# A change to a kernel

A Trainium2 kernel in raw Bass. Each change is traced through the code before it is run; then its result is given, and at the end why.

## The inputs

From the reference program:

~~~python
kernel_name = 'mk_flamingo_gated_d1_seqx_r8_d2ca86'
~~~

The reference program's inputs, by name, type and shape:

~~~text
x: float32 [2, 256, 256]
ctx_2048: float32 [2, 512, 256]
mask_BxS2_bk0: bool [2, 512]
g_xattn: float32 [1]
g_ffn: float32 [1]
L0_ffn_router_w: float32 [16, 256]
L0_ffn_router_bias: float32 [16]
L0_ffn_Wu: float32 [16, 256, 128]
L0_ffn_Wg: float32 [16, 256, 128]
L0_ffn_Wd: float32 [16, 128, 256]
L0_ffn_Su: float32 [1, 256, 256]
L0_ffn_Sg: float32 [1, 256, 256]
L0_ffn_Sd: float32 [1, 256, 256]
~~~

## The kernel

This version passes the check below. Lines that stand in the diff are not repeated here, as marked.

~~~python
from contextlib import ExitStack
import concourse.bass as bass
from concourse import mybir
F32 = mybir.dt.float32
F32R = mybir.dt.float32r
BF16 = mybir.dt.bfloat16
ALU = mybir.AluOpType
ACT = mybir.ActivationFunctionType
AX = mybir.AxisListType
# ... lines 10 to 15 stand in the diff
    E, _, F = Wu.shape
    NK = D // P
    NT = B * S // P
    TB = S // P
    NM = M // P
    NS = Su.shape[2] // F
# ... lines 22 to 29 stand in the diff
    with ExitStack() as stack:
        def sb(name, shape, dt=F32):
            return stack.enter_context(nc.sbuf_tensor(name, shape, dt))
        def sem(name):
            return stack.enter_context(nc.semaphore(name))
# ... lines 35 to 40 stand in the diff
        ones_row = sb("ones_row", [P, P], BF16)
        neg_half = sb("neg_half", [P, NT])
        rank = sb("rank", [P, E])
        x_sb = sb("x_sb", [P, NT, D])
# ... lines 45 to 51 stand in the diff
        valid = sb("valid", [P, B])
        stats = sb("stats", [P, NT, 6])
        mean_var = sb("mean_var", [P, NT, 2])
        var_eps = sb("var_eps", [P, NT])
        rstd = sb("rstd", [P, NT])
        xn = sb("xn", [P, NT, D])
        xT_hi = sb("xT_hi", [P, B, NK, S], F32R)
        xT_lo = sb("xT_lo", [P, B, NK, S], F32R)
        ctxT_hi = sb("ctxT_hi", [P, B * NK, M], F32R)
# ... lines 61 to 68 stand in the diff
        tanh_g = sb("tanh_g", [P, 2])
        gate_valid = sb("gate_valid", [P, B])
# ... lines 71 to 77 stand in the diff
        rstd2 = sb("rstd2", [P, NT])
# ... lines 79 to 86 stand in the diff
        at_max = sb("at_max", [P, NT, E])
        first = sb("first", [P, NT, E])
        second = sb("second", [P, NT, E])
        top = sb("top", [P, NT])
        top_rank = sb("top_rank", [P, NT])
        logit_max = sb("logit_max", [P, NT])
        centred = sb("centred", [P, NT, E])
        expd = sb("expd", [P, NT, E])
        total = sb("total", [P, NT])
        inv_total = sb("inv_total", [P, NT])
        comb = sb("comb", [P, NT, NE])
        wug_hi = sb("wug_hi", [P, 2, WUG], F32R)
        wug_lo = sb("wug_lo", [P, 2, WUG], F32R)
        wd_hi = sb("wd_hi", [P, 2, D], F32R)
        wd_lo = sb("wd_lo", [P, 2, D], F32R)
        silu = sb("silu", [P, 2, NT * P])
# ... lines 103 to 117 stand in the diff
        rstd_ready = sem("rstd_ready")
        xn_ready = sem("xn_ready")
        turned = sem("turned")
# ... lines 121 to 133 stand in the diff
        u_done, g_done, y_done = sem("u_done"), sem("g_done"), sem("y_done")
        silu_done, mul_done = sem("silu_done"), sem("mul_done")
        h_hi_done, h_lo_done = sem("h_hi_done"), sem("h_lo_done")
# ... lines 137 to 162 stand in the diff
                for n, w in enumerate((Su, Sg)):
                    sp.dma_start(w_raw[:, j, n * NK * F:(n + 1) * NK * F].rearrange("p (k f) -> p k f", k=NK),
                                 w[0, :, cols].rearrange("(k p) f -> p k f", p=P)).then_inc(w_landed[j % 2], 16)
                sp.dma_start(w_raw[:, j, WUG:WW], Sd[0, cols, :]).then_inc(w_landed[j % 2], 16)
            with sp.Fori(0, E // 2) as i:
                for par in range(2):
                    e = 2 * i + par
                    sp.wait_ge(w_landed[par], 48 * i + 48)
                    for n, w in enumerate((Wu, Wg)):
                        sp.dma_start(
                            w_raw[:, bass.ds(e + NS, 1), n * NK * F:(n + 1) * NK * F].rearrange(
                                "p o (k f) -> p (o k) f", k=NK),
                            w[bass.ds(e, 1), :, :].rearrange("o (k p) f -> p (o k) f", p=P),
                        ).then_inc(w_landed[par], 16)
# ... lines 177 to 207 stand in the diff
                pool.wait_ge(wug_hi_done, e + 1)
                pool.tensor_tensor(wug_lo[:, par, :], w_raw[:, bass.ds(e, 1), 0:WUG],
                                   wug_hi[:, par, :].bitcast(F32), ALU.subtract).then_inc(wug_lo_done, 1)
            def wd_low(e, par):
                pool.wait_ge(wd_hi_done, e + 1)
                pool.tensor_tensor(wd_lo[:, par, :], w_raw[:, bass.ds(e, 1), WUG:WW],
                                   wd_hi[:, par, :].bitcast(F32), ALU.subtract).then_inc(wd_lo_done, 1)
# ... lines 215 to 224 stand in the diff
            step(0, 0)
            with pool.Fori(0, (NE - 4) // 2) as i:
                step(2 * i + 1, 1)
                step(2 * i + 2, 0)
            step(NE - 3, 1)
# ... lines 230 to 270 stand in the diff
                    act.wait_ge(g_done, after)
                act.copy(wug_hi[:, par, :], w_raw[:, bass.ds(e, 1), 0:WUG]).then_inc(wug_hi_done, 1)
            def wd_high(e, par, after):
# ... lines 274 to 284 stand in the diff
                act.wait_ge(u_done, e + 1)
                act.activation(silu[:, par, :], view(U_BANK[par]), ACT.Silu).then_inc(silu_done, 1)
                if more == 2:
                    wug_high(e + 2, par, e + 1, landed)
                act.wait_ge(mul_done, e + 1)
                act.copy(h_hi[:, par, :], h[:, par, :]).then_inc(h_hi_done, 1)
                if more >= 1:
                    wd_high(e + 1, 1 - par, None if lead else e)
            step(0, 0, 96, lead=True)
            with act.Fori(0, (NE - 4) // 2) as i:
                step(2 * i + 1, 1, 48 * i + 96)
                step(2 * i + 2, 0, 48 * i + 144)
            step(NE - 3, 1, 48 * (NE // 2))
            step(NE - 2, 0, more=1)
            step(NE - 1, 1, more=0)
        @block.vector
        def _(dve):
            steps = [0]
            def link(ins):
# ... lines 304 to 387 stand in the diff
                link(dve.tensor_tensor(at_max[:], at_max[:], per_expert(rank[:]), ALU.mult))
# ... lines 389 to 394 stand in the diff
                                              op1=ALU.add))
                best(second[:], rest[:])
                link(dve.tensor_tensor(first[:], first[:], second[:], ALU.add))
                dve.wait_ge(expd_ready, 1)
                link(dve.tensor_reduce(total[:], expd[:], AX.X, ALU.add))
                link(dve.reciprocal(inv_total[:], total[:]))
                link(dve.tensor_tensor(expd[:], expd[:], per_token(inv_total[:]), ALU.mult))
# ... lines 402 to 408 stand in the diff
                dve.tensor_tensor(h[:, par, :], silu[:, par, :], view(G_BANK[par]), ALU.mult).then_inc(mul_done, 1)
            def h_low(e, par):
# ... lines 411 to 449 stand in the diff
            def turn_ctx(b, k):
                for m in range(NM):
                    ins = pe.transpose(bank[2 + 2 * b + k][:, m * P:(m + 1) * P],
                                       ctx_sb[:, NM * b + m, k * P:(k + 1) * P], ident[:])
                ins.then_inc(turned, 1)
            def turn_rows(b, rows, dst):
                for k in range(NK):
                    for t in range(TB):
# ... lines 458 to 487 stand in the diff
                    ins = pe.transpose(bank[PT_BANK[t]][:, m * P:(m + 1) * P], probs[:, t, m * P:(m + 1) * P],
# ... lines 489 to 545 stand in the diff
                down(2 * i + 2, 0)
                up_gate(2 * i + 4, 0)
                down(2 * i + 3, 1)
            up_gate(NE - 1, 1)
            down(NE - 2, 0)
            down(NE - 1, 1)
_INS = ["x", "ctx_2048", "mask_BxS2_bk0", "g_xattn", "g_ffn", "L0_ffn_router_w", "L0_ffn_router_bias", "L0_ffn_Wu",
        "L0_ffn_Wg", "L0_ffn_Wd", "L0_ffn_Su", "L0_ffn_Sg", "L0_ffn_Sd"]
def kernel(**inputs):
    import numpy as np
    import concourse.bacc as bacc
    from concourse.bass_utils import run_bass_kernel_spmd
    nc = bacc.Bacc("TRN2", target_bir_lowering=False, num_devices=1)
    arrays, args = {}, []
    for name in _INS:
        a = np.ascontiguousarray(inputs[name])
        arrays[f"in_{name}"] = a
        args.append(nc.dram_tensor(f"in_{name}", a.shape, mybir.dt.from_np(a.dtype), kind="ExternalInput").ap())
    out = nc.dram_tensor("out", arrays["in_x"].shape, F32, kind="ExternalOutput").ap()
    flamingo_block(nc, *args, out)
    r = run_bass_kernel_spmd(nc, [arrays], core_ids=[0])
    return r.results[0]["out"]
~~~

## The check

Each version is built for the chip and then run in the instruction-level simulator with its race detector on. The run must end, and the outputs must be finite and agree with the reference within bounds. A version can fail by a data race, a semaphore race, a deadlock, NaN or inf, wrong values, a read of memory that it has not written, or a refusal by the build. The simulator fills memory that was never written with NaN and refuses most reads of bytes that still belong to an earlier tile.

## Change 1, to the kernel above

~~~diff
--- before.py
+++ after.py
@@ -10,6 +10,7 @@
 P = 128
 MASKED = -1e30
 EPS = 1e-5
+WARM = 32
 def flamingo_block(nc, x, ctx_mem, mask, g_xattn, g_ffn, router_w, router_b, Wu, Wg, Wd, Su, Sg, Sd, out):
     B, S, D = x.shape
     M = ctx_mem.shape[1]
@@ -22,8 +23,8 @@
     NE = NS + E
     WUG = 2 * NK * F
     WW = WUG + D
-    SCALE = float(D) ** -0.5
     assert NK == 2 and TB == 2 and F == P and NS == 2 and B == 2
+    assert D & (D - 1) == 0 and D.bit_length() % 2 == 1
     x_v = x.rearrange("b (t p) d -> b p t d", p=P)
     out_v = out.rearrange("b (t p) d -> (b t) p d", p=P)
     ctx_v = ctx_mem.rearrange("b (m p) d -> b p m d", p=P)
@@ -35,6 +36,9 @@
         bank = [stack.enter_context(nc.psum_tensor(f"bank{i}", [P, 512], F32)) for i in range(8)]
         SCORE_BANK = [6, 7, 0, 1]
         PT_BANK = [2, 3, 4, 5]
+        READ_BANK = [6, 7, 2, 3]
+        F_BANK = [4, 5]
+        LOGIT_BANK, TURNED_LOGIT_BANK = 4, 5
         U_BANK, G_BANK = [0, 1], [6, 7]
         Y_BANK = [[2, 3], [4, 5]]
         ident = sb("ident", [P, P])
@@ -45,7 +49,7 @@
         ctx_sb = sb("ctx_sb", [P, B * NM, D])
         mask_sb = sb("mask_sb", [P, B, M], mybir.dt.uint8)
         gates = sb("gates", [P, 2])
-        rw_sb = sb("rw_sb", [E, D])
+        rw_sb = sb("rw_sb", [P, D])
         rb_sb = sb("rb_sb", [P, E])
         w_raw = sb("w_raw", [P, NE, WW])
         mask_bias = sb("mask_bias", [P, B, M], BF16)
@@ -61,8 +65,7 @@
         ctxT_lo = sb("ctxT_lo", [P, B * NK, M], F32R)
         ctx_hi = sb("ctx_hi", [P, B * NM, D], F32R)
         ctx_lo = sb("ctx_lo", [P, B * NM, D], F32R)
-        row_max = sb("row_max", [P, NT])
-        exp_bias = sb("exp_bias", [P, NT])
+        neg_max = sb("neg_max", [P, NT])
         probs = sb("probs", [P, NT, M])
         row_sum = sb("row_sum", [P, NT])
         inv_sum = sb("inv_sum", [P, NT])
@@ -71,7 +74,7 @@
         coef = sb("coef", [P, NT])
         pT_hi = sb("pT_hi", [P, NT, NM, P], F32R)
         pT_lo = sb("pT_lo", [P, NT, NM, P], F32R)
-        x1 = sb("x1", [P, NT, D])
+        acc = sb("acc", [P, NT, D])
         stats2 = sb("stats2", [P, NT, 6])
         mean_var2 = sb("mean_var2", [P, NT, 2])
         var_eps2 = sb("var_eps2", [P, NT])
@@ -79,8 +82,9 @@
         xn2 = sb("xn2", [P, NT, D])
         fT_hi = sb("fT_hi", [P, B, NK, S], F32R)
         fT_lo = sb("fT_lo", [P, B, NK, S], F32R)
-        rwT_hi = sb("rwT_hi", [P, NK, E], F32R)
-        rwT_lo = sb("rwT_lo", [P, NK, E], F32R)
+        rwT_hi = sb("rwT_hi", [P, NK, P], F32R)
+        rwT_lo = sb("rwT_lo", [P, NK, P], F32R)
+        logitsT = sb("logitsT", [E, NT * P])
         logits = sb("logits", [P, NT, E])
         biased = sb("biased", [P, NT, E])
         rest = sb("rest", [P, NT, E])
@@ -103,15 +107,16 @@
         h = sb("h", [P, 2, NT * P])
         h_hi = sb("h_hi", [P, 2, NT * P], F32R)
         h_lo = sb("h_lo", [P, 2, NT * P], F32R)
-        acc = sb("acc", [P, NT, D])
-        result = sb("result", [P, NT, D])
         x_landed = [sem(f"x_landed{b}") for b in range(B)]
         ctx_landed = [sem(f"ctx_landed{b}") for b in range(B)]
-        small_landed = sem("small_landed")
+        mask_landed = sem("mask_landed")
+        gates_landed = sem("gates_landed")
+        router_landed = sem("router_landed")
         w_landed = [sem(f"w_landed{p}") for p in range(2)]
         out_stored = sem("out_stored")
         pool_step = sem("pool_step")
-        consts_ready = sem("consts_ready")
+        ident_ready, ones_ready, rank_ready = sem("ident_ready"), sem("ones_ready"), sem("rank_ready")
+        rw_cleared = sem("rw_cleared")
         mask_ready = sem("mask_ready")
         dve_step = sem("dve_step")
         var_ready = sem("var_ready")
@@ -121,13 +126,13 @@
         hi_ready = sem("hi_ready")
         lo_ready = sem("lo_ready")
         ctx_split = sem("ctx_split")
-        ctx_hi_ready = sem("ctx_hi_ready")
+        ctx_high = sem("ctx_high")
         scores_ready = sem("scores_ready")
-        bias_ready = sem("bias_ready")
+        max_ready = sem("max_ready")
         probs_ready = sem("probs_ready")
         tanh_ready = sem("tanh_ready")
         read_ready = sem("read_ready")
-        x1_ready = sem("x1_ready")
+        xn2_ready = sem("xn2_ready")
         logits_ready = sem("logits_ready")
         centred_ready = sem("centred_ready")
         expd_ready = sem("expd_ready")
@@ -137,26 +142,38 @@
         wug_hi_done, wug_lo_done = sem("wug_hi_done"), sem("wug_lo_done")
         wd_hi_done, wd_lo_done = sem("wd_hi_done"), sem("wd_lo_done")
         acc_done = sem("acc_done")
-        result_ready = sem("result_ready")
+        last_y = sem("last_y")
+        last_sum = sem("last_sum")
+        logits_turned = sem("logits_turned")
+        logitsT_ready = sem("logitsT_ready")
         def view(i, n=512):
             return bank[i][:, 0:n]
-        splits = [(view(2 + k), ctxT_hi[:, k, :], ctxT_lo[:, k, :]) for k in range(NK)]
-        splits += [(view(6, NK * E), rwT_hi[:].rearrange("p k e -> p (k e)"), rwT_lo[:].rearrange("p k e -> p (k e)"))]
-        splits += [(view(b), xT_hi[:, b].rearrange("p k s -> p (k s)"), xT_lo[:, b].rearrange("p k s -> p (k s)"))
-                   for b in range(B)]
-        splits += [(view(4 + k), ctxT_hi[:, NK + k, :], ctxT_lo[:, NK + k, :]) for k in range(NK)]
-        FIRST_PT = len(splits)
-        splits += [(view(PT_BANK[t]), pT_hi[:, t].rearrange("p m s -> p (m s)"),
-                    pT_lo[:, t].rearrange("p m s -> p (m s)")) for t in range(NT)]
-        FIRST_F = len(splits)
-        splits += [(view(2 + b), fT_hi[:, b].rearrange("p k s -> p (k s)"), fT_lo[:, b].rearrange("p k s -> p (k s)"))
-                   for b in range(B)]
+        def flat(v):
+            return v.rearrange("p a s -> p (a s)")
+        splits, SPLIT = [], {}
+        def split(name, src, hi, lo):
+            SPLIT[name] = len(splits)
+            splits.append((src, hi, lo))
+        for k in range(NK):
+            split(f"ctx0{k}", view(2 + k), ctxT_hi[:, k, :], ctxT_lo[:, k, :])
+        split("x0", view(0), flat(xT_hi[:, 0]), flat(xT_lo[:, 0]))
+        split("x1", view(1), flat(xT_hi[:, 1]), flat(xT_lo[:, 1]))
+        for k in range(NK):
+            split(f"ctx1{k}", view(4 + k), ctxT_hi[:, NK + k, :], ctxT_lo[:, NK + k, :])
+        for name in ("p0", "p1", "p2", "f0", "p3", "router", "f1"):
+            n = int(name[1]) if name != "router" else 0
+            if name[0] == "p":
+                split(name, view(PT_BANK[n]), flat(pT_hi[:, n]), flat(pT_lo[:, n]))
+            elif name[0] == "f":
+                split(name, view(F_BANK[n]), flat(fT_hi[:, n]), flat(fT_lo[:, n]))
+            else:
+                split(name, view(1, NK * P), flat(rwT_hi[:]), flat(rwT_lo[:]))
         block = stack.enter_context(nc.Block())
         @block.sync
         def _(sp):
             sp.dma_start(x_sb[:, 0:TB, :], x_v[0]).then_inc(x_landed[0], 16)
+            sp.dma_start(x_sb[:, TB:NT, :], x_v[1]).then_inc(x_landed[1], 16)
             sp.dma_start(ctx_sb[:, 0:NM, :], ctx_v[0]).then_inc(ctx_landed[0], 16)
-            sp.dma_start(x_sb[:, TB:NT, :], x_v[1]).then_inc(x_landed[1], 16)
             sp.dma_start(ctx_sb[:, NM:2 * NM, :], ctx_v[1]).then_inc(ctx_landed[1], 16)
             for j in range(NS):
                 cols = slice(j * F, (j + 1) * F)
@@ -177,31 +194,33 @@
                     sp.dma_start(w_raw[:, bass.ds(e + NS, 1), WUG:WW],
                                  Wd[bass.ds(e, 1), :, :].rearrange("o p d -> p o d")).then_inc(w_landed[par], 16)
             for t in range(NT):
-                sp.wait_ge(result_ready, t + 1)
-                sp.dma_start(out_v[t], result[:, t, :]).then_inc(out_stored, 16)
+                sp.wait_ge(last_sum, t + 1)
+                sp.dma_start(out_v[t], acc[:, t, :]).then_inc(out_stored, 16)
             sp.wait_ge(out_stored, 16 * NT)
         @block.gpsimd
         def _(pool):
+            pool.memset(ones_row[:], 1.0).then_inc(pool_step, 1)
+            pool.wait_ge(pool_step, 1)
+            pool.affine_select(out=ones_row[:], in_=ones_row[:], compare_op=ALU.is_equal, fill=0.0, base=0,
+                               pattern=[[0, P]], channel_multiplier=1).then_inc(ones_ready, 1)
             pool.memset(ident[:], 1.0).then_inc(pool_step, 1)
-            pool.wait_ge(pool_step, 1)
+            pool.wait_ge(pool_step, 2)
             pool.affine_select(out=ident[:], in_=ident[:], compare_op=ALU.is_equal, fill=0.0, base=0,
-                               pattern=[[-1, P]], channel_multiplier=1).then_inc(consts_ready, 1)
-            pool.memset(neg_half[:], -0.5).then_inc(consts_ready, 1)
-            pool.memset(ones_row[:], 1.0).then_inc(pool_step, 1)
-            pool.wait_ge(pool_step, 2)
-            pool.affine_select(out=ones_row[:], in_=ones_row[:], compare_op=ALU.is_equal, fill=0.0, base=0,
-                               pattern=[[0, P]], channel_multiplier=1).then_inc(consts_ready, 1)
+                               pattern=[[-1, P]], channel_multiplier=1).then_inc(ident_ready, 1)
+            pool.memset(neg_half[:], -0.5).then_inc(pool_step, 1)
+            pool.memset(rw_sb[:], 0.0).then_inc(rw_cleared, 1)
             pool.iota(rank[:], pattern=[[-1, E]], base=E, channel_multiplier=0,
-                      allow_small_or_imprecise_dtypes=True).then_inc(consts_ready, 1)
-            pool.memset(acc[:], 0.0).then_inc(acc_done, 1)
-            pool.memset(comb[:], 1.0).then_inc(consts_ready, 1)
+                      allow_small_or_imprecise_dtypes=True).then_inc(rank_ready, 1)
+            pool.wait_ge(pool_step, 3)
             for b in range(B):
                 pool.wait_ge(var_ready, b + 1)
                 pool.tensor_tensor(rstd[:, TB * b:TB * b + TB], var_eps[:, TB * b:TB * b + TB],
                                    neg_half[:, TB * b:TB * b + TB], ALU.pow).then_inc(rstd_ready, 1)
             for b in range(B):
                 rows = slice(NM * b, NM * b + NM)
-                pool.wait_ge(ctx_hi_ready, b + 1)
+                pool.wait_ge(ctx_landed[b], 16)
+                pool.tensor_copy(ctx_hi[:, rows, :], ctx_sb[:, rows, :]).then_inc(ctx_high, 1)
+                pool.wait_ge(ctx_high, b + 1)
                 pool.tensor_tensor(ctx_lo[:, rows, :], ctx_sb[:, rows, :], ctx_hi[:, rows, :].bitcast(F32),
                                    ALU.subtract).then_inc(ctx_split, 1)
             def wug_low(e, par):
@@ -215,10 +234,10 @@
             wug_low(0, 0)
             wug_low(1, 1)
             wd_low(0, 0)
-            for t in range(NT):
-                pool.wait_ge(var_ready, B + t + 1)
-                pool.tensor_tensor(rstd2[:, t:t + 1], var_eps2[:, t:t + 1], neg_half[:, t:t + 1],
-                                   ALU.pow).then_inc(rstd_ready, 1)
+            for b in range(B):
+                pool.wait_ge(var_ready, B + b + 1)
+                pool.tensor_tensor(rstd2[:, TB * b:TB * b + TB], var_eps2[:, TB * b:TB * b + TB],
+                                   neg_half[:, TB * b:TB * b + TB], ALU.pow).then_inc(rstd_ready, 1)
             def step(e, par):
                 wug_low(e + 2, par)
                 wd_low(e + 1, 1 - par)
@@ -230,41 +249,21 @@
             wd_low(NE - 1, 1)
         @block.scalar
         def _(act):
-            act.dma_start(gates[:, 0:1], g_xattn.rearrange("(o n) -> o n", o=1).broadcast_to([P, 1])).then_inc(small_landed, 16)
-            act.dma_start(gates[:, 1:2], g_ffn.rearrange("(o n) -> o n", o=1).broadcast_to([P, 1])).then_inc(small_landed, 16)
             act.dma_start(mask_sb[:].rearrange("p b m -> p (b m)"),
-                          mask.rearrange("(o b) m -> o (b m)", o=1).broadcast_to([P, B * M])).then_inc(small_landed, 16)
-            act.dma_start(rb_sb[:], router_b.rearrange("(o n) -> o n", o=1).broadcast_to([P, E])).then_inc(small_landed, 16)
-            act.dma_start(rw_sb[:], router_w).then_inc(small_landed, 16)
-            def high(n):
-                src, hi, _ = splits[n]
-                act.wait_ge(turned, n + 1)
+                          mask.rearrange("(o b) m -> o (b m)", o=1).broadcast_to([P, B * M])).then_inc(mask_landed, 16)
+            act.dma_start(gates[:, 0:1], g_xattn.rearrange("(o n) -> o n", o=1).broadcast_to([P, 1])).then_inc(gates_landed, 16)
+            act.dma_start(gates[:, 1:2], g_ffn.rearrange("(o n) -> o n", o=1).broadcast_to([P, 1])).then_inc(gates_landed, 16)
+            act.dma_start(rb_sb[:], router_b.rearrange("(o n) -> o n", o=1).broadcast_to([P, E])).then_inc(router_landed, 16)
+            act.wait_ge(rw_cleared, 1)
+            act.dma_start(rw_sb[0:E, :], router_w).then_inc(router_landed, 16)
+            def high(name):
+                src, hi, _ = splits[SPLIT[name]]
+                act.wait_ge(turned, SPLIT[name] + 1)
                 act.copy(hi, src).then_inc(hi_ready, 1)
-            high(0)
-            high(1)
-            high(2)
-            high(3)
-            act.wait_ge(ctx_landed[0], 16)
-            act.copy(ctx_hi[:, 0:NM, :], ctx_sb[:, 0:NM, :]).then_inc(ctx_hi_ready, 1)
-            high(4)
-            high(5)
-            high(6)
             def exponentials(t):
-                act.wait_ge(bias_ready, t + 1)
-                act.activation(probs[:, t, :], view(SCORE_BANK[t]), ACT.Exp, bias=exp_bias[:, t:t + 1],
-                               scale=SCALE, accum_out=row_sum[:, t:t + 1]).then_inc(probs_ready, 1)
-            act.wait_ge(small_landed, 5 * 16)
-            act.activation(tanh_g[:], gates[:], ACT.Tanh).then_inc(tanh_ready, 1)
-            exponentials(0)
-            exponentials(1)
-            high(FIRST_PT)
-            exponentials(2)
-            act.wait_ge(ctx_landed[1], 16)
-            act.copy(ctx_hi[:, NM:2 * NM, :], ctx_sb[:, NM:2 * NM, :]).then_inc(ctx_hi_ready, 1)
-            high(FIRST_PT + 1)
-            exponentials(3)
-            high(FIRST_PT + 2)
-            high(FIRST_PT + 3)
+                act.wait_ge(max_ready, t + 1)
+                act.activation(probs[:, t, :], view(SCORE_BANK[t]), ACT.Exp, bias=neg_max[:, t:t + 1],
+                               scale=1.0, accum_out=row_sum[:, t:t + 1]).then_inc(probs_ready, 1)
             def wug_high(e, par, after, count):
                 act.wait_ge(w_landed[par], count)
                 if after is not None:
@@ -274,11 +273,30 @@
                 if after is not None:
                     act.wait_ge(y_done, after)
                 act.copy(wd_hi[:, par, :], w_raw[:, bass.ds(e, 1), WUG:WW]).then_inc(wd_hi_done, 1)
+            high("ctx00")
+            high("ctx01")
+            high("x0")
+            act.wait_ge(gates_landed, 2 * 16)
+            act.activation(tanh_g[:], gates[:], ACT.Tanh).then_inc(tanh_ready, 1)
+            high("x1")
+            high("ctx10")
+            high("ctx11")
             wug_high(0, 0, None, 48)
+            exponentials(0)
             wug_high(1, 1, None, 48)
             wd_high(0, 0, None)
-            high(FIRST_F)
-            high(FIRST_F + 1)
+            exponentials(1)
+            high("p0")
+            high("p1")
+            exponentials(2)
+            exponentials(3)
+            high("p2")
+            high("f0")
+            high("p3")
+            high("router")
+            high("f1")
+            act.wait_ge(logits_ready, 1)
+            act.copy(logitsT[:], bank[LOGIT_BANK][0:E, :]).then_inc(logitsT_ready, 1)
             act.wait_ge(centred_ready, 1)
             act.activation(expd[:], centred[:], ACT.Exp).then_inc(expd_ready, 1)
             def step(e, par, landed=None, more=2, lead=False):
@@ -304,84 +322,80 @@
                 steps[0] += 1
                 ins.then_inc(dve_step, 1)
                 dve.wait_ge(dve_step, steps[0])
-            def low(n):
+            def low(name):
+                n = SPLIT[name]
                 src, hi, lo = splits[n]
                 dve.wait_ge(hi_ready, n + 1)
                 dve.tensor_tensor(lo, src, hi.bitcast(F32), ALU.subtract).then_inc(lo_ready, 1)
-            def moments(b):
-                dve.wait_ge(x_landed[b], 16)
+            def moments(src, b, st, mv, ve, scale):
+                tiles = range(TB * b, TB * b + TB)
+                for t in tiles:
+                    ins = dve.bn_stats(st[:, t, :], src[:, t, :])
+                link(ins)
+                for t in tiles:
+                    ins = dve.bn_aggr(mv[:, t, :], st[:, t, :])
+                link(ins)
+                both = slice(TB * b, TB * b + TB)
+                dve.tensor_scalar(ve[:, both], mv[:, both, 1], EPS, scale, ALU.add, ALU.mult).then_inc(var_ready, 1)
+            def normalise(src, dst, b, mv, rs, count, done):
+                dve.wait_ge(rstd_ready, count)
                 for t in range(TB * b, TB * b + TB):
-                    link(dve.bn_stats(stats[:, t, :], x_sb[:, t, :]))
-                    link(dve.bn_aggr(mean_var[:, t, :], stats[:, t, :]))
-                dve.tensor_scalar(var_eps[:, TB * b:TB * b + TB], mean_var[:, TB * b:TB * b + TB, 1], EPS, None,
-                                  ALU.add).then_inc(var_ready, 1)
-            def normalise(b):
-                dve.wait_ge(rstd_ready, b + 1)
-                for t in range(TB * b, TB * b + TB):
-                    dve.tensor_scalar(xn[:, t, :], x_sb[:, t, :], mean_var[:, t, 0:1], rstd[:, t:t + 1],
-                                      ALU.subtract, ALU.mult).then_inc(xn_ready, 1)
-            moments(0)
-            dve.wait_ge(small_landed, 5 * 16)
-            dve.tensor_scalar(mask_bias[:], mask_sb[:], 1.0, -MASKED / SCALE, ALU.subtract,
-                              ALU.mult).then_inc(mask_ready, 1)
-            link(dve.tensor_reduce(valid[:], mask_sb[:], AX.X, ALU.max))
-            normalise(0)
-            low(0)
-            low(1)
-            low(2)
-            moments(1)
-            low(3)
-            normalise(1)
-            low(4)
-            low(5)
-            low(6)
-            dve.wait_ge(tanh_ready, 1)
-            link(dve.tensor_scalar(gate_valid[:], valid[:], tanh_g[:, 0:1], None, ALU.mult))
+                    dve.tensor_scalar(dst[:, t, :], src[:, t, :], mv[:, t, 0:1], rs[:, t:t + 1],
+                                      ALU.subtract, ALU.mult).then_inc(done, 1)
             def maximum(t):
                 dve.wait_ge(scores_ready, t + 1)
-                link(dve.tensor_reduce(row_max[:, t:t + 1], view(SCORE_BANK[t]), AX.X, ALU.max))
-                dve.tensor_scalar(exp_bias[:, t:t + 1], row_max[:, t:t + 1], -SCALE, None,
-                                  ALU.mult).then_inc(bias_ready, 1)
-            def residual(t):
+                dve.tensor_reduce(neg_max[:, t:t + 1], view(SCORE_BANK[t]), AX.X, ALU.max,
+                                  negate=True).then_inc(max_ready, 1)
+            def attended(t):
+                dve.wait_ge(probs_ready, t + 1)
                 link(dve.reciprocal(inv_sum[:, t:t + 1], row_sum[:, t:t + 1]))
                 link(dve.tensor_scalar(coef[:, t:t + 1], inv_sum[:, t:t + 1], gate_valid[:, t // TB:t // TB + 1], None,
                                        ALU.mult))
                 dve.wait_ge(read_ready, t + 1)
-                link(dve.scalar_tensor_tensor(out=x1[:, t, :], in0=bank[SCORE_BANK[t]][:, 0:D],
-                                              scalar=coef[:, t:t + 1], in1=x_sb[:, t, :], op0=ALU.mult, op1=ALU.add))
-                link(dve.bn_stats(stats2[:, t, :], x1[:, t, :]))
-                link(dve.bn_aggr(mean_var2[:, t, :], stats2[:, t, :]))
-                dve.tensor_scalar(var_eps2[:, t:t + 1], mean_var2[:, t, 1:2], EPS, None, ALU.add).then_inc(var_ready, 1)
-            def normalise2(t):
-                dve.wait_ge(rstd_ready, B + t + 1)
-                dve.tensor_scalar(xn2[:, t, :], x1[:, t, :], mean_var2[:, t, 0:1], rstd2[:, t:t + 1],
-                                  ALU.subtract, ALU.mult).then_inc(x1_ready, 1)
+                return dve.scalar_tensor_tensor(out=acc[:, t, :], in0=bank[READ_BANK[t]][:, 0:D],
+                                                scalar=coef[:, t:t + 1], in1=x_sb[:, t, :], op0=ALU.mult, op1=ALU.add)
+            for b in range(B):
+                dve.wait_ge(x_landed[b], 16)
+                moments(x_sb, b, stats, mean_var, var_eps, float(D))
+            normalise(x_sb, xn, 0, mean_var, rstd, 1, xn_ready)
+            low("ctx00")
+            low("ctx01")
+            low("x0")
+            dve.wait_ge(mask_landed, 16)
+            dve.tensor_scalar(mask_bias[:], mask_sb[:], 1.0, -MASKED, ALU.subtract, ALU.mult).then_inc(mask_ready, 1)
+            normalise(x_sb, xn, 1, mean_var, rstd, 2, xn_ready)
+            low("x1")
+            low("ctx10")
+            low("ctx11")
             maximum(0)
             maximum(1)
+            link(dve.tensor_reduce(valid[:], mask_sb[:], AX.X, ALU.max))
+            dve.wait_ge(tanh_ready, 1)
+            link(dve.tensor_scalar(gate_valid[:], valid[:], tanh_g[:, 0:1], None, ALU.mult))
+            low("p0")
+            low("p1")
             maximum(2)
-            low(FIRST_PT)
+            attended(0)
+            link(attended(1))
+            moments(acc, 0, stats2, mean_var2, var_eps2, 1.0)
             maximum(3)
-            low(FIRST_PT + 1)
-            residual(0)
-            low(FIRST_PT + 2)
-            residual(1)
-            normalise2(0)
-            low(FIRST_PT + 3)
-            normalise2(1)
-            residual(2)
-            residual(3)
-            normalise2(2)
-            normalise2(3)
-            low(FIRST_F)
-            low(FIRST_F + 1)
+            low("p2")
+            normalise(acc, xn2, 0, mean_var2, rstd2, B + 1, xn2_ready)
+            low("f0")
+            low("p3")
+            low("router")
+            attended(2)
+            link(attended(3))
+            moments(acc, 1, stats2, mean_var2, var_eps2, 1.0)
+            for c in range(NS):
+                ins = dve.tensor_copy(comb[:, :, c], tanh_g[:, 1:2].broadcast_to([P, NT]))
+            link(ins)
+            normalise(acc, xn2, 1, mean_var2, rstd2, B + 2, xn2_ready)
+            low("f1")
             def per_token(v):
                 return v.unsqueeze(2).broadcast_to([P, NT, E])
             def per_expert(v):
                 return v.unsqueeze(1).broadcast_to([P, NT, E])
-            dve.wait_ge(logits_ready, 1)
-            link(dve.tensor_copy(logits[:], bank[4][:, 0:NT * E].rearrange("p (t e) -> p t e", t=NT)))
-            link(dve.tensor_reduce(logit_max[:], logits[:], AX.X, ALU.max))
-            dve.tensor_tensor(centred[:], logits[:], per_token(logit_max[:]), ALU.subtract).then_inc(centred_ready, 1)
             def best(choice, values):
                 link(dve.tensor_reduce(top[:], values, AX.X, ALU.max))
                 link(dve.tensor_tensor(at_max[:], values, per_token(top[:]), ALU.is_equal))
@@ -389,6 +403,8 @@
                 link(dve.tensor_reduce(top_rank[:], at_max[:], AX.X, ALU.max))
                 link(dve.tensor_tensor(choice, per_expert(rank[:]), per_token(top_rank[:]), ALU.is_equal))
             def route():
+                dve.wait_ge(rank_ready, 1)
+                dve.wait_ge(router_landed, 2 * 16)
                 link(dve.tensor_tensor(biased[:], logits[:], per_expert(rb_sb[:]), ALU.add))
                 best(first[:], biased[:])
                 link(dve.scalar_tensor_tensor(out=rest[:], in0=first[:], scalar=-1e38, in1=biased[:], op0=ALU.mult,
@@ -402,7 +418,8 @@
                 link(dve.tensor_tensor(expd[:], expd[:], first[:], ALU.mult))
                 link(dve.tensor_reduce(total[:], expd[:], AX.X, ALU.add))
                 link(dve.reciprocal(inv_total[:], total[:]))
-                link(dve.tensor_tensor(comb[:, :, NS:NE], expd[:], per_token(inv_total[:]), ALU.mult))
+                dve.scalar_tensor_tensor(out=comb[:, :, NS:NE], in0=expd[:], scalar=tanh_g[:, 1:2],
+                                         in1=per_token(inv_total[:]), op0=ALU.mult, op1=ALU.mult).then_inc(acc_done, 1)
             def gated(e, par):
                 dve.wait_ge(silu_done, e + 1)
                 dve.wait_ge(g_done, e + 1)
@@ -411,39 +428,44 @@
                 dve.wait_ge(h_hi_done, e + 1)
                 dve.tensor_tensor(h_lo[:, par, :], h[:, par, :], h_hi[:, par, :].bitcast(F32),
                                   ALU.subtract).then_inc(h_lo_done, 1)
-            def accumulate(e, par):
+            def accumulate(e, par, tiles):
                 dve.wait_ge(y_done, e + 1)
                 dve.wait_ge(acc_done, e + 1)
-                for t in range(NT):
+                for t in tiles:
                     ins = dve.scalar_tensor_tensor(
                         out=acc[:, t, :], in0=bank[Y_BANK[par][t // 2]][:, (t % 2) * D:(t % 2) * D + D],
                         scalar=comb[:, t, bass.ds(e, 1)], in1=acc[:, t, :], op0=ALU.mult, op1=ALU.add)
-                ins.then_inc(acc_done, 1)
-            dve.wait_ge(consts_ready, 5)
+                return ins
+            dve.wait_ge(logits_turned, 1)
+            link(dve.tensor_copy(logits[:], bank[TURNED_LOGIT_BANK][:, 0:NT * E].rearrange("p (t e) -> p t e", t=NT)))
+            link(dve.tensor_reduce(logit_max[:], logits[:], AX.X, ALU.max))
+            dve.tensor_tensor(centred[:], logits[:], per_token(logit_max[:]), ALU.subtract).then_inc(centred_ready, 1)
             gated(0, 0)
             h_low(0, 0)
             route()
             def step(e, par):
                 gated(e, par)
-                accumulate(e - 1, 1 - par)
+                accumulate(e - 1, 1 - par, range(0, NT // 2))
                 h_low(e, par)
+                accumulate(e - 1, 1 - par, range(NT // 2, NT)).then_inc(acc_done, 1)
             with dve.Fori(0, (NE - 4) // 2) as i:
                 step(2 * i + 1, 1)
                 step(2 * i + 2, 0)
             step(NE - 3, 1)
             step(NE - 2, 0)
             step(NE - 1, 1)
-            accumulate(NE - 1, 1)
-            dve.wait_ge(acc_done, NE + 1)
+            dve.wait_ge(acc_done, NE)
             for t in range(NT):
-                dve.scalar_tensor_tensor(out=result[:, t, :], in0=acc[:, t, :], scalar=tanh_g[:, 1:2],
-                                         in1=x1[:, t, :], op0=ALU.mult, op1=ALU.add).then_inc(result_ready, 1)
+                dve.wait_ge(last_y, t + 1)
+                dve.scalar_tensor_tensor(
+                    out=acc[:, t, :], in0=bank[Y_BANK[1][t // 2]][:, (t % 2) * D:(t % 2) * D + D],
+                    scalar=comb[:, t, NE - 1:NE], in1=acc[:, t, :], op0=ALU.mult, op1=ALU.add).then_inc(last_sum, 1)
         @block.tensor
         def _(pe):
-            def product(dst, pairs, opened=False):
+            def product(dst, pairs, closed=True):
                 for n, ((l_hi, l_lo), (r_hi, r_lo)) in enumerate(pairs):
-                    last = n == len(pairs) - 1
-                    pe.matmul(dst, l_hi, r_hi, start=(n == 0 and not opened), stop=False)
+                    last = closed and n == len(pairs) - 1
+                    pe.matmul(dst, l_hi, r_hi, start=(n == 0), stop=False)
                     pe.matmul(dst, l_hi, r_lo, start=False, stop=False)
                     ins = pe.matmul(dst, l_lo, r_hi, start=False, stop=last)
                 return ins
@@ -458,30 +480,17 @@
                         ins = pe.transpose(dst[:, k * S + t * P:k * S + (t + 1) * P],
                                            rows[:, TB * b + t, k * P:(k + 1) * P], ident[:])
                 ins.then_inc(turned, 1)
-            pe.wait_ge(consts_ready, 5)
-            pe.wait_ge(ctx_landed[0], 16)
-            turn_ctx(0, 0)
-            turn_ctx(0, 1)
-            pe.wait_ge(small_landed, 5 * 16)
-            for k in range(NK):
-                ins = pe.transpose(bank[6][:, k * E:(k + 1) * E], rw_sb[:, k * P:(k + 1) * P], ident[0:E, 0:E])
-            ins.then_inc(turned, 1)
-            pe.wait_ge(xn_ready, TB)
-            turn_rows(0, xn, bank[0])
-            pe.wait_ge(xn_ready, NT)
-            turn_rows(1, xn, bank[1])
-            pe.wait_ge(ctx_landed[1], 16)
-            turn_ctx(1, 0)
-            turn_ctx(1, 1)
-            pe.wait_ge(mask_ready, 1)
-            def scores(t, splits_done):
-                b, c = t // TB, slice((t % TB) * P, (t % TB + 1) * P)
-                pe.wait_ge(lo_ready, splits_done)
+            def tokens(t):
+                return t // TB, slice((t % TB) * P, (t % TB + 1) * P)
+            def scores(t, last_split):
+                b, c = tokens(t)
+                pe.wait_ge(lo_ready, SPLIT[last_split] + 1)
                 dst = view(SCORE_BANK[t])
-                pe.matmul(dst, ones_row[:], mask_bias[:, b, :], start=True, stop=False)
                 product(dst, [((xT_hi[:, b, k, c], xT_lo[:, b, k, c]),
                                (ctxT_hi[:, NK * b + k, :], ctxT_lo[:, NK * b + k, :]))
-                              for k in range(NK)], opened=True).then_inc(scores_ready, 1)
+                              for k in range(NK)], closed=False)
+                pe.wait_ge(mask_ready, 1)
+                pe.matmul(dst, ones_row[:], mask_bias[:, b, :], start=False, stop=True).then_inc(scores_ready, 1)
             def turn_probs(t):
                 pe.wait_ge(probs_ready, t + 1)
                 for m in range(NM):
@@ -489,57 +498,88 @@
                                        ident[:])
                 ins.then_inc(turned, 1)
             def readout(t):
-                b = t // TB
+                b, _ = tokens(t)
                 pe.wait_ge(ctx_split, b + 1)
-                pe.wait_ge(lo_ready, FIRST_PT + t + 1)
-                product(bank[SCORE_BANK[t]][:, 0:D],
+                pe.wait_ge(lo_ready, SPLIT[f"p{t}"] + 1)
+                product(bank[READ_BANK[t]][:, 0:D],
                         [((pT_hi[:, t, m, :], pT_lo[:, t, m, :]), (ctx_hi[:, NM * b + m, :], ctx_lo[:, NM * b + m, :]))
                          for m in range(NM)]).then_inc(read_ready, 1)
-            scores(0, 4)
-            scores(1, 4)
-            scores(2, 7)
+            pe.wait_ge(ones_ready, 1)
+            for _ in range(WARM):
+                pe.matmul(bank[7][:, 0:P], ones_row[:], ones_row[:], start=True, stop=True)
+            pe.wait_ge(ident_ready, 1)
+            pe.wait_ge(ctx_landed[0], 16)
+            turn_ctx(0, 0)
+            turn_ctx(0, 1)
+            pe.wait_ge(xn_ready, TB)
+            turn_rows(0, xn, bank[0])
+            scores(0, "x0")
+            pe.wait_ge(xn_ready, NT)
+            turn_rows(1, xn, bank[1])
+            pe.wait_ge(ctx_landed[1], 16)
+            turn_ctx(1, 0)
+            turn_ctx(1, 1)
+            scores(1, "x0")
             turn_probs(0)
-            scores(3, 7)
+            scores(2, "ctx11")
             turn_probs(1)
             readout(0)
+            scores(3, "ctx11")
+            readout(1)
             turn_probs(2)
-            readout(1)
+            pe.wait_ge(xn2_ready, TB)
+            turn_rows(0, xn2, bank[F_BANK[0]])
             turn_probs(3)
+            pe.wait_ge(router_landed, 2 * 16)
+            for k in range(NK):
+                ins = pe.transpose(bank[1][:, k * P:(k + 1) * P], rw_sb[:, k * P:(k + 1) * P], ident[:])
+            ins.then_inc(turned, 1)
             readout(2)
             readout(3)
-            for b in range(B):
-                pe.wait_ge(x1_ready, TB * (b + 1))
-                turn_rows(b, xn2, bank[2 + b])
-            pe.wait_ge(lo_ready, FIRST_F + B)
-            for t in range(NT):
-                b, c = t // TB, slice((t % TB) * P, (t % TB + 1) * P)
-                ins = product(bank[4][:, t * E:(t + 1) * E],
-                              [((fT_hi[:, b, k, c], fT_lo[:, b, k, c]), (rwT_hi[:, k, :], rwT_lo[:, k, :]))
-                               for k in range(NK)])
-            ins.then_inc(logits_ready, 1)
-            def up_gate(e, par, lead=False):
+            def up_gate(e, par, batches=range(B), first=False):
                 pe.wait_ge(wug_lo_done, e + 1)
+                cut = slice(batches[0], batches[-1] + 1)
                 for n, (banks, freed, done) in enumerate(((U_BANK, silu_done, u_done), (G_BANK, mul_done, g_done))):
-                    if not lead:
+                    if not first:
                         pe.wait_ge(freed, e - 1)
                     cols = [slice((n * NK + k) * F, (n * NK + k + 1) * F) for k in range(NK)]
-                    product(view(banks[par]), [((wug_hi[:, par, cols[k]], wug_lo[:, par, cols[k]]),
-                                                (fT_hi[:, :, k, :], fT_lo[:, :, k, :]))
-                                               for k in range(NK)]).then_inc(done, 1)
+                    ins = product(bank[banks[par]][:, cut.start * S:cut.stop * S],
+                                  [((wug_hi[:, par, cols[k]], wug_lo[:, par, cols[k]]),
+                                    (fT_hi[:, cut, k, :], fT_lo[:, cut, k, :])) for k in range(NK)])
+                    if cut.stop == B:
+                        ins.then_inc(done, 1)
             def down(e, par, lead=False):
                 pe.wait_ge(wd_lo_done, e + 1)
                 pe.wait_ge(h_lo_done, e + 1)
                 if not lead:
                     pe.wait_ge(acc_done, e)
+                last = isinstance(e, int) and e == NE - 1
                 for t in range(NT):
                     c = slice(t * P, (t + 1) * P)
                     ins = product(bank[Y_BANK[par][t // 2]][:, (t % 2) * D:(t % 2) * D + D],
                                   [((h_hi[:, par, c], h_lo[:, par, c]), (wd_hi[:, par, :], wd_lo[:, par, :]))])
-                ins.then_inc(y_done, 1)
-            up_gate(0, 0, lead=True)
-            up_gate(1, 1, lead=True)
+                    if last:
+                        ins.then_inc(last_y, 1)
+                if not last:
+                    ins.then_inc(y_done, 1)
+            pe.wait_ge(lo_ready, SPLIT["router"] + 1)
+            up_gate(0, 0, batches=[0], first=True)
+            up_gate(1, 1, batches=[0], first=True)
+            pe.wait_ge(xn2_ready, NT)
+            turn_rows(1, xn2, bank[F_BANK[1]])
+            pe.wait_ge(lo_ready, SPLIT["f1"] + 1)
+            up_gate(0, 0, batches=[1], first=True)
+            product(view(LOGIT_BANK), [((rwT_hi[:, k, :], rwT_lo[:, k, :]), (fT_hi[:, :, k, :], fT_lo[:, :, k, :]))
+                                       for k in range(NK)]).then_inc(logits_ready, 1)
+            up_gate(1, 1, batches=[1], first=True)
+            pe.wait_ge(logitsT_ready, 1)
+            for t in range(NT):
+                ins = pe.transpose(bank[TURNED_LOGIT_BANK][:, t * E:(t + 1) * E], logitsT[:, t * P:(t + 1) * P],
+                                   ident[0:E, 0:E])
+            ins.then_inc(logits_turned, 1)
             down(0, 0, lead=True)
             up_gate(2, 0)
+            pe.wait_ge(centred_ready, 1)
             down(1, 1, lead=True)
             with pe.Fori(0, (NE - 4) // 2) as i:
                 up_gate(2 * i + 3, 1)
~~~

### Trace

1. Hunks in order.
- `WARM`; `SCALE` goes; an assert on D.
- New `READ_BANK` [6,7,2,3], `F_BANK` [4,5], `LOGIT_BANK` 4, `TURNED_LOGIT_BANK` 5.
- `rw_sb` becomes [P,D], `rwT_*` [P,NK,P]; new `neg_max`, `logitsT`; `acc` replaces `x1` and `result`.
- Semaphores split or renamed; new `last_y`, `last_sum`, `logits_turned`, `logitsT_ready`.
- `splits` order: ctx00=0, ctx01=1, x0=2, x1=3, ctx10=4, ctx11=5, p0=6, p1=7, p2=8, f0=9, p3=10, router=11, f1=12.
- SP: x loads first, stores `acc` behind `last_sum`.
- Pool: constants reordered, clears `rw_sb`, writes `ctx_hi`, `rstd2` per batch; the memsets of `acc` and `comb` go.
- ACT, DVE, PE: new order, `negate=True`, gate folded into `comb`, split `accumulate`, per-tile last `down` and last sum.

2. Shapes. NK=2 gives D=256, `bit_length` 9, assert holds. NT=4, S=256; `view` of 512 into `probs[:, t, :]` gives M=512.

3. Counters. PE increments `turned` for ctx00, ctx01, x0, x1, ctx10, ctx11, p0, p1, p2, f0, p3, router, f1, which is the split order. ACT's `high` calls and DVE's `low` calls follow the same order, so `hi_ready` and `lo_ready` at n+1 name split n. `var_ready` reaches 1, 2 from x and 3, 4 from `acc`; Pool waits `B + b + 1` = 3, 4. `rstd_ready` waits are 1, 2, 3, 4, one per Pool `pow`.

4. Deadlock in the front? `scores(0)` needs `lo_ready` 3 and `mask_ready` 1; DVE gives both before `normalise(..., 1, ...)`, with no later PE product needed. `exponentials(0)` sits behind `wug_high(0, ...)`, which needs only `w_landed[0]` 48. `high("p0")` follows `exponentials(1)`: `max_ready` 2 needs `scores(1)`, issued before `turn_probs(0)`. `readout(0)` needs `lo_ready` 7 and `readout(1)` 8, both before DVE's `maximum(2)`. Pool's `rstd2` waits sit behind `wug_low(1,1)` and `wd_low(0,0)`, whose high parts ACT makes before `exponentials(1)`. `turn_probs(2)` precedes PE's `xn2_ready` 2 wait, and DVE's `low("p2")` precedes that `normalise`. No cycle shows.

5. Banks in the attention part.
- Bank 7: warm-up matmuls, then `scores(1)`, both on PE. `readout(1)` follows `lo_ready` 8, hence `high("p1")` and `exponentials(1)`.
- Bank 6: `readout(0)` follows `turn_probs(0)`'s `probs_ready` 1.
- Banks 0, 1: `scores(2)`, `scores(3)` wait `lo_ready` 6, past x0 and x1. The router transpose into bank 1 follows `turn_probs(3)`'s `probs_ready` 4, which follows `max_ready` 4.
- Banks 2, 3: `turn_probs(0/1)` follow `lo_ready` 3; `readout(2)` waits `lo_ready` 9, `readout(3)` 11, past p0, p1.
- Bank 4: p2 after `lo_ready` 8. f0 waits `xn2_ready` 2, which DVE raises after `low("p2")` in its FIFO; `low("p2")` itself waited `hi_ready` 9.
- Bank 5: p3, then f1 after `lo_ready` 12.
Each reuse has a wait behind its last reader.

6. Banks in the expert lead-in. `up_gate(0,0,[0])` writes banks 0 and 6, `up_gate(1,1,[0])` banks 1 and 7, after `lo_ready` 12: router split done, `attended(0/1)` earlier on DVE. Can `up_gate(0,0,[1])` clear an open group? The batch 0 group in columns 0:256 is finished; the Trainium skill, PSUM — Partial Sum Buffer, states that a first matmul clears bits and leaves data. The logit product in bank 4 follows `lo_ready` 13. The logit transposes into bank 5 follow `logitsT_ready`. `down(0,0)` writes banks 2, 3 after `h_lo_done` 1, later on DVE than `attended(2/3)`. `down(1,1)` writes 4, 5 after `centred_ready`.

7. Values and first writers. `rstd` = ((var+EPS)·D)^-0.5 carries the old `SCALE`, so `scale=1.0`, `-MASKED` and `bias=neg_max` agree. `rw_sb` is cleared, then rows 0:E land behind `rw_cleared`. `comb[:, :, 0:NS]` gets `tanh_g[:, 1:2]`, the rest comes from `route`; `acc` starts as the residual from `attended`. `acc_done` gets 1 from `route`, so `accumulate(e)` waiting e+1 matches the old memset count; steps 1..NE-1 bring it to NE, the value of the final wait. `attended(0)` has no link, but `link(attended(1))` follows and its inner links come after it. Pool writes `ctx_hi` and reads it behind `ctx_high`; whether the builder takes `pool.tensor_copy` into float32r the Trainium skill does not say.

8. Middle of the loop. `down(e)` waits `acc_done` e, which marks `accumulate(e-2)` fully done, the last reader of that parity's Y banks. `y_done` is raised once after all four tiles, so `accumulate` never overlaps its own `down`. At e=3: PE waits `acc_done` 3 (accumulate 1), writes banks 4, 5; DVE reads them after `y_done` 4. `y_done` ends at NE-1, the largest value DVE asks for. The split loop is ordered.

9. The last `down(NE-1, 1)`. Destination `bank[Y_BANK[1][t // 2]][:, (t % 2) * D:(t % 2) * D + D]`:
- t=0: bank 4, columns 0:256, `last_y` 1.
- t=1: bank 4, columns 256:512, `last_y` 2.
- t=2: bank 5, columns 0:256, `last_y` 3.
- t=3: bank 5, columns 256:512, `last_y` 4.
DVE runs `dve.wait_ge(last_y, t + 1)` and reads the same slice. At t=0 it may read bank 4 as soon as `last_y` is 1. Does anything hold PE's t=1 product back? All waits of `down` stand before the `for t` loop; none waits on `last_sum`. So three matmuls write bank 4, all 128 partitions, while DVE reads bank 4 columns 0:256. Is DVE kept away another way? Its prior wait is `acc_done` NE, its own second half of `accumulate(NE-2)` on banks 2, 3, which ties it to no matmul of the last `down`. The Trainium skill, PSUM — Partial Sum Buffer, states that a TensorE write and a VectorE read in one bank and quadrant collide even on disjoint columns. The pair t=2 read, t=3 write in bank 5 is the same case. Before the change the single `y_done` increment after tile 3 ordered this.

10. Stores. SP reads `acc[:, t, :]` after `last_sum` t+1, and later DVE writes touch other tiles only. Lines 489 to 545 outside the diff are left out and not judged.

11. Weighing. Counters, waits and values hold through the front and the loop. The unordered pair is step 9: DVE's read of bank 4 against PE's write of tile 1 in that bank, then bank 5. The order is missing on every schedule, though real overlap depends on timing, since DVE may still be on banks 2, 3. A build refusal over the Pool float32r write or `negate=True` would come earlier but is not shown by any printed line. The forecast is a PSUM bank conflict in the last sum.

Verdict before the run: it fails with a data race (chance of passing: 35 in 100).

### Result

The version failed with a data race.

~~~text
PsumBankConflict: PSUM bank conflict (core 0): DVE READ(bank4) and the earlier PE WRITE(bank4) both use PSUM bank 4, partitions 0-31, and nothing orders them: the earlier instruction is PE instruction #618 and engine DVE is only synchronized with PE instructions through #615.
Prior Instruction I-1101 :  PE Matmult out=[dt.float32@bank4_set+256:[[512, 128], [1, 256]]] in=[dt.float32r@wd_hi_set+256:[[512, 128], [1, 256]], dt.float32r@h_lo_set+640:[[1024, 128], [1, 128]]] start_tensor_calc=False stop_tensor_calc=True tile_size=(128, 128) tile_position=(0, 0)  update:S[last_y]++1
Current Instruction I-681 : DVE TensorScalarPtr wait:S[last_y]>=1 out=[dt.float32@acc_set:[[1024, 128], [1, 256]]] in=[dt.float32@bank4_set:[[512, 128], [1, 256]], dt.float32@comb_set+17:[[72, 128], [1, 1]], dt.float32@acc_set:[[1024, 128], [1, 256]]] op0=AluOpType.mult reverse0=False op1=AluOpType.add reverse1=False apply_transpose=False is_tensor_scalar_addr=False is_scalar_tensor_tensor=True is_tensor_tensor_scan=False negate_second_output=False  update:S[last_sum]++1
~~~

## Trying a fix

Step 9 found this: PE instruction #618 closes tile 1 at `bank4_set+256`, while DVE's `S[last_y]>=1` covers PE only through #615, tile 0. A repair must wait for both tiles of a bank; changing DVE's count cures bank 5 too and keeps the per-tile signals.

~~~diff
--- before.py
+++ after.py
@@ -457,5 +457,5 @@
             dve.wait_ge(acc_done, NE)
             for t in range(NT):
-                dve.wait_ge(last_y, t + 1)
+                dve.wait_ge(last_y, 2 * (t // 2) + 2)
                 dve.scalar_tensor_tensor(
                     out=acc[:, t, :], in0=bank[Y_BANK[1][t // 2]][:, (t % 2) * D:(t % 2) * D + D],
~~~

The waits become 2, 2, 4, 4. Tiles 0 and 1 are read once bank 4 is complete, while PE may still write bank 5; tiles 2 and 3 follow the last matmul. PE raises `last_y` to exactly 4 without waiting on `last_sum`, so no deadlock is added. The remaining risk is a wrong value hidden behind the reported conflict, though the run had already reached the last sum. Chance of passing: 92 in 100.

The patched version passed the check.

The pass confirms the patched waits in the simulator, on no chip. The patch cures the fault in both shared banks. Of the change it gives up the overlap of tile 0's sum with tile 1's product, and of tile 2's with tile 3's; the sums from bank 4 may still overlap the products into bank 5. The try's "must wait for both tiles of a bank" is too strong: another place to mend is the destination, where a free bank for each tile would keep release per tile.

## Why change 1 failed

The Trainium skill, PSUM — Partial Sum Buffer, gives the rule: two engines may not use one bank and quadrant at once, even on disjoint columns. The kernel before the change also packed two tiles per bank, but its single `y_done` increment after tile 3 held the reader back. By that page a chip is harmed whenever the accesses overlap: a collision error and mostly wrong reads.

The trace in hindsight. The forecast was right; step 9 decided it.

- Step 9's "second half of `accumulate(NE-2)` on banks 2, 3" is false: tiles 2 and 3 give `t // 2` = 1, bank 3 only.
- Step 11's "may still be on banks 2, 3" is false too: the bank 2 half precedes `h_low`, which the last `down` waits for.
- Step 10's "left out and not judged" is false: those lines stand in the diff.

The doubts of steps 7 and 11 are settled: the build accepted `pool.tensor_copy` into float32r and `negate=True`.

To carry over. When a change splits one completion signal for a group of matmul outputs into one signal per tile, list the PSUM bank of each tile. Check that the reader released for tile t shares no bank and quadrant with a tile the PE has yet to write, whatever the columns, unless a wait holds that write back until the read is done.
